# Edge MLP, sorted aggregation, attention and GRU of a graph network

A Trainium2 kernel in raw Bass, and a series of changes to it. Each change is traced through the code, then its result is given.

The kernel runs 32 blocks of 512 edges through a three-layer MLP, with each fp32 operand split into a rounded part and a rest for the matmuls. GpSimd scatters the messages of blocks 0 to 29 by computed row into `sorted_d`, where each of eight sorts has its own region; the sync engine reloads these rows in 30 chunks, and TensorE sums them with one-hot matrices. The last two blocks are summed directly without the scatter. A node phase of dense layers, norms, attention over heads and a GRU follows, in buffers that reuse the SBUF bytes of the edge phase. Every engine has its own instruction stream, and explicit semaphores with running counts order the hand-overs between engines and their reuse of bytes and PSUM banks.

## The inputs

The reference program's inputs, by name, type and shape:

~~~text
x: float32 [512, 256]
src: int32 [16384]
dst: int32 [16384]
edge_attr_512: float32 [16384, 512]
L0_gnn_m0_w: float32 [512, 256]
L0_gnn_m0_b: float32 [256]
L0_gnn_m1_w: float32 [256, 256]
L0_gnn_m1_b: float32 [256]
L0_gnn_m2_w: float32 [256, 256]
L0_gnn_m2_b: float32 [256]
L0_gnn_d0_w: float32 [256, 1024]
L0_gnn_d0_b: float32 [1024]
L0_gnn_d1_w: float32 [1024, 1024]
L0_gnn_d1_b: float32 [1024]
L0_gnn_d2_w: float32 [1024, 256]
L0_gnn_d2_b: float32 [256]
L0_gnn_ln1_g: float32 [256]
L0_gnn_ln1_b: float32 [256]
L0_gnn_ln2_g: float32 [256]
L0_gnn_ln2_b: float32 [256]
L1_gnn_Wq: float32 [256, 256]
L1_gnn_Wk: float32 [256, 256]
L1_gnn_Wv: float32 [256, 256]
L1_gnn_O_w: float32 [256, 256]
L1_gnn_O_b: float32 [256]
L1_gnn_ln1_w: float32 [256]
L1_gnn_ln1_b: float32 [256]
L1_gnn_f1_w: float32 [256, 512]
L1_gnn_f1_b: float32 [512]
L1_gnn_f2_w: float32 [512, 256]
L1_gnn_f2_b: float32 [256]
L1_gnn_ln2_w: float32 [256]
L1_gnn_ln2_b: float32 [256]
L1_gnn_gru_w_ih: float32 [256, 768]
L1_gnn_gru_w_hh: float32 [256, 768]
L1_gnn_gru_b_ih: float32 [768]
L1_gnn_gru_b_hh: float32 [768]
~~~

## The kernel

This version passes the check below. Parts that the changes do not touch are left out, as marked.

~~~python
from contextlib import ExitStack
import concourse.bass as bass
from concourse import mybir
F32 = mybir.dt.float32
F32R = mybir.dt.float32r
BF16 = mybir.dt.bfloat16
FP16 = mybir.dt.float16
I32 = mybir.dt.int32
ALU = mybir.AluOpType
ACT = mybir.ActivationFunctionType
AX_X = mybir.AxisListType.X
P = 128
N = 512
H = 256
E = 16384
EIN = 512
D = 1024
HEADS = 8
DH = H // HEADS
BLK = 512
TB = BLK // P
NBLK = E // BLK
KE = EIN // P
KH = H // P
KD = D // P
NC = N // P
LN_EPS = 1e-5
PACK_BITS = 12
DIRECT = (NBLK - 2, NBLK - 1)
SORT_BLOCKS = (4,) * 6 + (3,) * 2
SORTS = len(SORT_BLOCKS)
SORT_FIRST = tuple(sum(SORT_BLOCKS[:s]) for s in range(SORTS))
COLS_SORT = max(SORT_BLOCKS) * TB
TILES = COLS_SORT + NC - 1
CHUNK = 5
SORT_TILES = tuple(n * TB + NC - 1 for n in SORT_BLOCKS)
CHUNKS = [(s, c, min(CHUNK, SORT_TILES[s] - c * CHUNK)) for s in range(SORTS) for c in range(-(-SORT_TILES[s] // CHUNK))]
NQ = len(CHUNKS)
COUNT_AFTER = (6, 13, 20, 26)
COUNTS = len(COUNT_AFTER) + 1
ROW = H + 3
RSQRT_SEED = 0x5F3759DF - (1 << 22)
COLS = {}
_at = 0
for _name, _n in (("m0_b", KH), ("m1_b", KH), ("ln1_g", KH), ("ln1_b", KH), ("d0_b", KD), ("d1_b", KD),
                  ("t_ln1_w", KH), ("t_ln1_b", KH), ("f1_b", 4), ("t_ln2_w", KH), ("t_ln2_b", KH)):
    COLS[_name] = (_at, _n)
    _at += _n
NCOLS = _at
ROWS = {}
# ... lines 51 to 56 left out
NROWS = _at
def gnn_kernel(nc, x_rows_d, edges_d, src_d, dst_d, w0_d, w1_d, w2_d, m2b_d, cols_d, rows_d, d0_d, d1_d, d2_d,
               wqk_d, wv_d, wo_d, f1_d, f2_d, wih_d, whh_d, out_d):
    ctx = ExitStack()
    with ctx:
        mem = [ctx]
        def sb(name, shape, dt=F32):
            return mem[0].enter_context(nc.sbuf_tensor(name, shape, dt))
        def sem(name):
            return ctx.enter_context(nc.semaphore(name))
# ... lines 67 to 82 left out
        group_at = sb("group_at", [P, NC, SORTS])
        sort_row = sb("sort_row", [P, SORTS])
        group_row = sb("group_row", [P, NC, SORTS])
        tile_no = sb("tile_no", [P, SORTS, TB, CHUNK])
        tile_past = sb("tile_past", [P, 3, SORTS, TB, CHUNK])
        rank = sb("rank", [P, NC, SORTS, COLS_SORT])
        place_f = sb("place_f", [P, SORTS * COLS_SORT])
        place_mem.close()
        mem[0] = ctx
        d1_w = sb("d1_w", [P, KD, D])
        edge_mem = ExitStack()
        mem[0] = edge_mem
        w_raw = sb("w_raw", [P, (KE + 2 * KH) * H])
# ... lines 96 to 131 left out
        def flat(x, par):
            return x[:, par].rearrange("p k e -> p (k e)")
        HALF_X = KE * BLK // 2
# ... lines 135 to 144 left out
        mem[0] = node_mem
        rows = sb("rows", [P, NROWS])
        res = sb("res", [P, NC, H])
        hat = sb("hat", [P, NC, H])
        stats = sb("stats", [P, NC, 6])
        mean_var = sb("mean_var", [P, NC, 2])
        half_var = sb("half_var", [P, NC])
        rstd = sb("rstd", [P, NC])
        sq = sb("sq", [P, NC])
        h_rows = sb("h_rows", [P, NC, H])
        skip = sb("skip", [P, NC, H])
        skip2 = sb("skip2", [P, NC, H])
        xp = sb("xp", [P, NC, H])
        act_T = sb("act_T", [P, KH, N])
        bias_sum = sb("bias_sum", [P, 2, H])
# ... lines 160 to 191 left out
        b_gru_hi = sb("b_gru_hi", [P, 4 * H], F32R)
        b_gru_lo = sb("b_gru_lo", [P, 4 * H], F32R)
        ones = sb("ones", [P, P], F32R)
        cand = sb("cand", [P, NC, H])
        f1_T = sb("f1_T", [P, 4, N])
        wqk_turned = sb("wqk_turned", [P, KH, 2 * H])
        prod = (prod01[:, 0], prod01[:, 1], prod2[:], f1_T[:].rearrange("p k n -> p (k n)"))
        rz = prod01[:, 0].rearrange("p (c n) -> p c n", c=NC)
        one_less_z = prod01[:, 1, 0:NC * H].rearrange("p (c f) -> p c f", c=NC)
        kept = prod01[:, 1, NC * H:].rearrange("p (c f) -> p c f", c=NC)
        second_mem.close()
        node_mem.close()
        mem[0] = ctx
        ps = ctx.enter_context(nc.psum_tensor("ps", [P, 8, 512], F32))
        SUM, CNT = 4, 6
        group_sum = ps[:, SUM:SUM + 2].rearrange("p b (h f) -> p (b h) f", h=2)
        group_cnt = ps[:, CNT:CNT + 2].rearrange("p b (h n) -> p (b h) n", h=2)
        sorted_d = nc.dram_tensor("sorted_rows", (SORTS * TILES * P, ROW), F32, kind="Internal").ap()
        SCORE_BANK, OUT_BANK = (2, 6, 2), (0, 1, 3)
        D0_BANK = (4, 6, 7, 5)
        GRU_BANKS = (0, 4, 6, 0)
        NODE_HALF = (range(0, NC // 2), range(NC // 2, NC))
        NH = N // 2
        HALF = (slice(0, NH), slice(NH, N))
        def col(name, i):
            at, _ = COLS[name]
            return cols[:, at + i:at + i + 1]
        def span(name):
            at, size = ROWS[name]
            return at, at + size
        def row(name, lo=0, n=None):
            at, size = ROWS[name]
            return rows[:, at + lo:at + lo + (n or size)]
        def product_rows(c):
            return ps[:, 4 + c, 0:H]
        def sum_rows(c):
            return group_sum[:, c]
        def turned_bank(half, k):
            return ps[:, 2 + half, k * NH:(k + 1) * NH]
        def row_half(r):
            return r.rearrange("p (a f) -> p a f", a=1).to_broadcast([P, NC // 2, H])
        def bias_row(i):
            return bias_sum[:, i]
        def row_all(name):
            return row(name).rearrange("p (a f) -> p a f", a=1).to_broadcast([P, NC, H])
# ... lines 237 to 246 left out
        x_hi_done, x_lo_done = sem("x_hi_done"), sem("x_lo_done")
        l0_done, l1_done, l2_done = sem("l0_done"), sem("l1_done"), sem("l2_done")
        gelu0, gelu1, gelu2 = sem("gelu0"), sem("gelu1"), sem("gelu2")
        gelu0_hi, gelu1_hi = sem("gelu0_hi"), sem("gelu1_hi")
        lo0_done, lo1_done = sem("lo0_done"), sem("lo1_done")
        m2_biased, ids_in = sem("m2_biased"), sem("ids_in")
        filled = [sem(f"filled{s}") for s in range(SORTS)]
        scattered = [sem("scattered0"), sem("scattered1")]
        reloaded = [sem("reloaded0"), sem("reloaded1")]
        sorted_hi_done, sorted_ready, sorted_summed = sem("sorted_hi_done"), sem("sorted_ready"), sem("sorted_summed")
        direct_split, direct_hot_done, direct_summed = sem("direct_split"), sem("direct_hot_done"), sem("direct_summed")
        count_out, count_step = sem("count_out"), sem("count_step")
        hat_ready, hat_turned, act_ready = sem("hat_ready"), sem("hat_turned"), sem("act_ready")
# ... lines 260 to 263 left out
        d2w_hi_done, d2w_split = sem("d2w_hi_done"), sem("d2w_split")
        qkv_done, qkv_out = sem("qkv_done"), sem("qkv_out")
        scores_ready, exp_done = sem("scores_ready"), sem("exp_done")
        prod_ready, prod_summed = sem("prod_ready"), sem("prod_summed")
        x1_out, x1_ready, gathered = sem("x1_out"), sem("x1_ready"), sem("gathered")
        rz_weights = sem("rz_weights")
        wqk_ready = sem("wqk_ready")
        bias_sums, b_hi_done, b_split = sem("bias_sums"), sem("b_hi_done"), sem("b_split")
        o_done, f1_done, f1_relu, f2_done = sem("o_done"), sem("f1_done"), sem("f1_relu"), sem("f2_done")
        gru_done, rz_sig = sem("gru_done"), sem("rz_sig")
        cand_ready, cand_tanh = sem("cand_ready"), sem("cand_tanh")
        out_ready, out_stored = sem("out_ready"), sem("out_stored")
        dve_step = sem("dve_step")
        W = [slice(g * KH * H, (g + 1) * KH * H) for g in range(4)]
        K_HALF = (slice(0, KE // 2), slice(KE // 2, KE))
        block = ctx.enter_context(nc.Block())
        def wait(eng, s, value):
            if not isinstance(value, int) or value > 0:
                eng.wait_ge(s, value)
        LAG_PREP, LAG_SUM = 5, 6
        COUNTS_OUT_AT = tuple(q + LAG_SUM + 1 for q in COUNT_AFTER[:-1])
        def bank_x(b):
            return 2 + b % 2
        def bank_y(b):
            return 3 - b % 2
        def last_of_sort(q):
            return q + 1 == NQ or CHUNKS[q + 1][0] != CHUNKS[q][0]
        def place_of(b, t):
            sort = max(s for s in range(SORTS) if SORT_FIRST[s] <= b)
            return sort * COLS_SORT + (b - SORT_FIRST[sort]) * TB + t
        @block.sync
        def _(sp):
            def load_x(b):
                wait(sp, x_lo_done, 2 * (b - 1))
                sp.dma_start(x_raw[:, b % 2].rearrange("p k e -> p (k e)"), edges_d[b]).then_inc(x_loaded[b % 2], 16)
            def fill(s):
                rows_s = sorted_d[s * TILES * P:(s * TILES + SORT_TILES[s]) * P].rearrange("(t p) f -> p t f", p=P)
                all_rows = no_edge[:].rearrange("p (a f) -> p a f", a=1).to_broadcast([P, SORT_TILES[s], ROW])
                sp.dma_start(rows_s, all_rows).then_inc(filled[s], 16)
            def reload(q):
                sort, c, n = CHUNKS[q]
                if c == 0:
                    past = SORT_FIRST[sort] + SORT_BLOCKS[sort]
                    for par in range(2):
                        sp.wait_ge(scattered[par], 64 * ((past + 1 - par) // 2))
                if q >= 2:
                    sp.wait_ge(sorted_ready, q - 1)
                at = (sort * TILES + CHUNK * c) * P
                sp.dma_start(sorted_raw[:, q % 2, 0:n], sorted_d[at:at + n * P].rearrange("(t p) f -> p t f", p=P)
                             ).then_inc(reloaded[q % 2], 16)
            for g, (ws, ks) in enumerate(zip(W[:2], K_HALF)):
                sp.dma_start(w_raw[:, ws], w0_d[:, ws]).then_inc(w_loaded[g], 16)
                sp.dma_start(x_raw[:, 0, ks].rearrange("p k e -> p (k e)"),
                             edges_d[0][:, ks.start * BLK:ks.stop * BLK]).then_inc(x0_loaded[g], 16)
            sp.dma_start(w_raw[:, W[2]], w1_d).then_inc(w_loaded[2], 16)
            sp.dma_start(w_raw[:, W[3]], w2_d).then_inc(w_loaded[3], 16)
            load_x(1)
            load_x(2)
            sp.wait_ge(consts, 1)
            fill(0)
            for b in range(NBLK):
                if b + 3 < NBLK:
                    load_x(b + 3)
                if b % 4 == 1 and b // 4 + 1 < SORTS:
                    fill(b // 4 + 1)
                if b == NBLK - 6:
                    sp.dma_start(x_rows[:].rearrange("p c f -> p (c f)"), x_rows_d).then_inc(early_loaded, 16)
                    sp.dma_start(d0_w[:].rearrange("p a b -> p (a b)"), d0_d).then_inc(early_loaded, 16)
                    sp.wait_ge(placed, 1)
                    sp.dma_start(d1_w[:].rearrange("p a b -> p (a b)"), d1_d).then_inc(early_loaded, 16)
                if b >= LAG_PREP - 1:
                    reload(b - LAG_PREP + 1)
            for q in range(NBLK - LAG_PREP + 1, NQ):
                reload(q)
            sp.wait_ge(direct_summed, len(DIRECT))
            sp.wait_ge(count_step, 1 + 4 * COUNTS)
            sp.dma_start(rows[:], rows_d.to_broadcast([P, NROWS])).then_inc(rows_loaded, 16)
            sp.wait_ge(d0_done, 2 * KD)
            sp.dma_start(d2_w, d2_d.rearrange("p (a b) -> p a b", b=H)).then_inc(d2_loaded, 16)
            sp.wait_ge(d1_done, KD)
            for dst, src in ((wqk, wqk_d), (wv, wv_d), (w_ih, wih_d), (w_hh, whh_d), (wo, wo_d), (f1_w, f1_d), (f2_w, f2_d)):
                sp.dma_start(dst[:].rearrange("p a b -> p (a b)"), src).then_inc(second_loaded, 16)
            for c in range(NC):
                sp.wait_ge(out_ready, c + 1)
                sp.dma_start(out_d[c], hat[:, c]).then_inc(out_stored, 16)
            sp.wait_ge(out_stored, 16 * NC)
        SECOND = 16 * 7
        @block.gpsimd
        def _(pool):
            pool.iota(iota_i[:], [[1, N]], base=0, channel_multiplier=0)
            pool.memset(group_hot[:], 0.0)
            pool.memset(no_edge[:], -1.0).then_inc(consts, 1)
            pool.memset(all_ones[:], 1.0).then_inc(ident_zero, 1)
            pool.memset(no_weight[:], 0.0)
            pool.memset(ident[:], 0.0).then_inc(ident_zero, 1)
            pool.wait_ge(ident_zero, 2)
            pool.affine_select(out=before_me[:], in_=all_ones[:], compare_op=ALU.is_gt, fill=0.0, base=0,
                               pattern=[[1, P]], channel_multiplier=-1)
            pool.affine_select(out=ident[:], in_=ident[:], compare_op=ALU.not_equal, fill=1.0, base=0,
                               pattern=[[-1, P]], channel_multiplier=1).then_inc(ident_ready, 1)
            pool.iota(sort_row[:], [[TILES * P, SORTS]], base=0, channel_multiplier=0,
                      allow_small_or_imprecise_dtypes=True)
            pool.iota(tile_no[:], [[0, SORTS], [CHUNK, TB], [1, CHUNK]], base=0, channel_multiplier=0,
                      allow_small_or_imprecise_dtypes=True).then_inc(consts, 1)
            pool.memset(count[:], 0.0).then_inc(count_step, 1)
            for b in range(DIRECT[0]):
                if b >= 2:
                    pool.wait_ge(scattered[b % 2], 64 * (b // 2))
                if b == 0:
                    pool.wait_ge(placed, 1)
                pool.tensor_copy(m2[:, b % 2, :, H:ROW], edge_id[:, b * TB:(b + 1) * TB]).then_inc(ids_in, 1)
                if b in SORT_FIRST:
                    pool.wait_ge(filled[SORT_FIRST.index(b)], 16)
                pool.wait_ge(ids_in, b + 1)
                for t in range(TB):
                    pool.wait_ge(gelu2, 2 * b + t // 2 + 1)
                    at = place_of(b, t)
                    pool.indirect_dma_start(out=sorted_d, out_offset=bass.IndirectOffsetOnAxis(ap=place[:, at:at + 1], axis=0),
                                            in_=m2[:, b % 2, t], in_offset=None).then_inc(scattered[b % 2], 16)
            pool.wait_ge(rows_loaded, 16)
            for i, (norm_bias, bias) in enumerate((("ln1_b", "d2_b"), ("t_ln1_b", "f2_b"))):
                pool.tensor_tensor(bias_sum[:, i], row(norm_bias), row(bias), ALU.add).then_inc(bias_sums, 2)
            pool.wait_ge(second_loaded, SECOND)
            pool.tensor_tensor(w_rz[:], w_ih[:, :, 0:2 * H], w_hh[:, :, 0:2 * H], ALU.add).then_inc(rz_weights, 1)
            one = slice(0, 1)
            ih, hh = rows[one, slice(*span("b_ih"))], rows[one, slice(*span("b_hh"))]
            pool.tensor_tensor(b_gru[one, 0:2 * H], ih[:, 0:2 * H], hh[:, 0:2 * H], ALU.add).then_inc(bias_sums, 1)
            pool.tensor_copy(b_gru[one, 2 * H:3 * H], ih[:, 2 * H:3 * H]).then_inc(bias_sums, 1)
            pool.tensor_copy(b_gru[one, 3 * H:4 * H], hh[:, 2 * H:3 * H]).then_inc(bias_sums, 1)
        @block.scalar
        def _(act):
            act.dma_start(src_i[:], src_d).then_inc(idx_loaded, 16)
            act.dma_start(dst_i[:], dst_d).then_inc(idx_loaded, 16)
            act.dma_start(cols[:], cols_d).then_inc(cols_loaded, 16)
            act.dma_start(m2b[:], m2b_d[:, 0:H].to_broadcast([P, H])).then_inc(m2b_loaded, 16)
            def round_x(b):
                for h in range(2):
                    if h == 0:
                        act.wait_ge(x_loaded[b % 2], 16 * ((b + 1) // 2))
                        wait(act, l0_done, 2 * (b - 1))
                    nc.scalar.activation(x_hi[:, b % 2, K_HALF[h]], x_raw[:, b % 2, K_HALF[h]],
                                         ACT.Copy).then_inc(x_hi_done, 1)
            def gelu(done, out_hi, bank, bias, rest_done, rests, hi_signal, signal, b, m):
                act.wait_ge(done, 2 * b + m + 1)
                nc.scalar.activation(out_hi[:, m], ps[:, bank], ACT.Gelu, bias=col(bias, m)).then_inc(hi_signal, 1)
                wait(act, rest_done, rests)
                nc.scalar.activation(m_out[:, m], ps[:, bank], ACT.Gelu, bias=col(bias, m)).then_inc(signal, 1)
            def gelu_0(b, m):
                gelu(l0_done, m0_hi, (1, bank_x(b - 1))[m], "m0_b", lo1_done, 2 * (b - 1) + m + 1, gelu0_hi, gelu0, b, m)
            def gelu_1(b, m):
                gelu(l1_done, m1_hi, (0, bank_x(b))[m], "m1_b", lo0_done, 2 * b + m + 1, gelu1_hi, gelu1, b, m)
            def gelu_2(b, h):
# ... lines 416 to 421 left out
                if b in DIRECT:
                    i = DIRECT.index(b)
                    act.wait_ge(x_lo_done, 2 * DIRECT[0] + 2)
                    act.wait_ge(l0_done, 2 * b + 2)
                    last = nc.scalar.activation(direct_hi[i][:, two], rows_in, ACT.Gelu)
                last.then_inc(gelu2, 1)
            def round_sorted(q):
                _, _, n = CHUNKS[q]
                act.wait_ge(reloaded[q % 2], 16 * (q // 2 + 1))
                wait(act, sorted_summed, q - 1)
                nc.scalar.activation(sorted_hi[:, q % 2, 0:n], sorted_raw[:, q % 2, 0:n, 0:H],
                                     ACT.Copy).then_inc(sorted_hi_done, 1)
            def counts_out(s):
                if s < COUNTS - 2:
                    act.wait_ge(sorted_summed, COUNT_AFTER[s] + 1)
                else:
                    act.wait_ge(direct_summed, s - COUNTS + 3)
                if s < COUNTS - 1:
                    wait(act, count_step, 1 + 4 * s)
                into = packed if s < COUNTS - 1 else packed_last
                for r in range(2):
                    nc.scalar.activation(into[:, r], ps[:, CNT + r], ACT.Copy).then_inc(count_out, 1)
# ... lines 444 to 488 left out
            def round_d1w(m):
                if m >= 2:
                    act.wait_ge(d1_done, m - 1)
                nc.scalar.activation(d1w_hi[:, m % 2], d1_w[:, :, m * P:(m + 1) * P], ACT.Copy).then_inc(d1w_hi_done, 1)
            def gelu_split_out(i, out, bias, hi):
                if i >= 4:
                    act.wait_ge(gelu_split, i - 3)
                nc.scalar.activation(d_T[:, i % 4, 0:hi.shape[-1]], out, ACT.Gelu, bias=bias)
                nc.scalar.activation(hi, out, ACT.Gelu, bias=bias).then_inc(gelu_out, 1)
# ... lines 498 to 516 left out
            def qkv(c):
                act.wait_ge(qkv_done, c + 1)
                nc.scalar.activation(qk_rows[:, c], ps[:, c % 2], ACT.Copy).then_inc(qkv_out, 1)
                nc.scalar.activation(v_rows[:, c], ps[:, 4 + c % 2, 0:H], ACT.Copy).then_inc(qkv_out, 1)
            act.wait_ge(second_loaded, SECOND)
            act.wait_ge(d2_done, NC)
            nc.scalar.activation(wqk_turned[:].rearrange("p k (t d h) -> p (k t) d h", t=2, h=HEADS),
                                 wqk[:].rearrange("p k (t h d) -> p (k t) d h", t=2, h=HEADS),
                                 ACT.Copy).then_inc(wqk_ready, 1)
            def exponential(c, at):
                act.wait_ge(scores_ready, at)
                nc.scalar.activation(probs[:, c], probs[:, c], ACT.Exp, scale=float(DH) ** -0.5).then_inc(exp_done, 1)
            def sums_out(c, at):
                act.wait_ge(prod_summed, at)
                nc.scalar.activation(x1[:, c], ps[:, OUT_BANK[c], 0:H], ACT.Copy).then_inc(x1_out, 1)
            affine(0, None, None)
            qkv(0)
# ... lines 534 to 543 left out
            sums_out(2, 6)
            act.wait_ge(bias_sums, 7)
            nc.scalar.activation(b_gru_hi[0:1], b_gru[0:1], ACT.Copy).then_inc(b_hi_done, 1)
            for half in range(2):
                affine(half, None, None)
# ... lines 549 to 569 left out
        def _(dve):
            def rest_x(b, h):
                dve.wait_ge(x_hi_done, 2 * b + h + 1)
                ks = K_HALF[h]
                nc.vector.tensor_tensor(x_lo[:, b % 2, ks], x_raw[:, b % 2, ks], x_hi[:, b % 2, ks].bitcast(F32),
                                        ALU.subtract).then_inc(x_lo_done, 1)
            def rest_w(g):
                dve.wait_ge(w_hi_done, g + 1)
                nc.vector.tensor_tensor(w_lo[:, W[g]], w_raw[:, W[g]], w_hi[:, W[g]].bitcast(F32),
                                        ALU.subtract).then_inc(w_split, 1)
            idx_steps = [0]
            def idx(ins):
                idx_steps[0] += 1
                ins.then_inc(idx_step, 1)
            def idx_wait():
                dve.wait_ge(idx_step, idx_steps[0])
            GROUP, LOCAL, FAR, NEAR = range(4)
            def group_edges():
# ... lines 588 to 591 left out
                idx(nc.vector.tensor_scalar(part_i[:, NEAR], dst_i[:], 2 * P - 1, None, ALU.bitwise_and))
                dve.wait_ge(consts, 1)
                idx_wait()
                for size in sorted(set(SORT_BLOCKS), reverse=True):
                    sorts = [s for s in range(SORTS) if SORT_BLOCKS[s] == size]
# ... lines 597 to 609 left out
            def place_edges():
                totals = ps[:, CNT].rearrange("p (g s c) -> p g s c", g=NC, s=SORTS)
                ranks = ps[:, CNT + 1].rearrange("p (g s c) -> p g s c", g=NC, s=SORTS)
                dve.wait_ge(ranked, 1)
                dve.wait_ge(consts, 2)
                idx(nc.vector.tensor_reduce(group_n[:], totals, AX_X, ALU.add))
                idx_wait()
                idx(nc.vector.tensor_scalar(group_i[:], group_n[:], float(P - 1), None, ALU.add))
                idx_wait()
                idx(nc.vector.tensor_scalar(group_i[:], group_i[:], 7, None, ALU.logical_shift_right))
                idx_wait()
                idx(nc.vector.tensor_scalar(group_at[:, 0], group_i[:, 0], 0.0, None, ALU.mult))
                idx(nc.vector.tensor_copy(group_at[:, 1], group_i[:, 0]))
                idx_wait()
                for g in (2, 3):
                    idx(nc.vector.tensor_tensor(group_at[:, g], group_at[:, g - 1], group_i[:, g - 1], ALU.add))
                    idx_wait()
                one = slice(0, 1)
                for g in (1, 2, 3):
# ... lines 629 to 631 left out
                idx(nc.vector.scalar_tensor_tensor(group_row[:], group_at[:], float(P), row_s, ALU.mult, ALU.add))
                idx_wait()
                idx(nc.vector.tensor_tensor(tile_past[one, 0], tile_past[one, 0], tile_past[one, 1], ALU.add))
                first = group_row[:].rearrange("p g (s a) -> p g s a", a=1).to_broadcast([P, NC, SORTS, COLS_SORT])
                idx(nc.vector.tensor_tensor(rank[:], ranks, first, ALU.add))
                idx_wait()
                idx(nc.vector.tensor_tensor(tile_group[one], tile_past[one, 0], tile_past[one, 2], ALU.add))
                idx(nc.vector.tensor_tensor(rank[:], rank[:], group_hot[:, :, :, COLS_SORT - 1:], ALU.mult))
                idx_wait()
                idx(nc.vector.tensor_reduce(place_f[:], rank[:].rearrange("p g s c -> p (s c) g"), AX_X, ALU.add))
                idx_wait()
                nc.vector.tensor_copy(place[:], place_f[:]).then_inc(placed, 1)
            def rest(hi, lo, signal, done, b, m):
                dve.wait_ge(signal, 2 * b + m + 1)
                nc.vector.tensor_tensor(lo[:, m], m_out[:, m], hi[:, m].bitcast(F32), ALU.subtract).then_inc(done, 1)
            def rest_0(b, m):
                rest(m0_hi, m0_lo, gelu0, lo0_done, b, m)
            def rest_1(b, m):
                rest(m1_hi, m1_lo, gelu1, lo1_done, b, m)
            def biased(b, h):
                dve.wait_ge(l2_done, 2 * b + h + 1)
                wait(dve, gelu2, 2 * b + h - 1)
                two = [P, 2, H]
                nc.vector.tensor_tensor(m2_in[:, h].rearrange("p (t f) -> p t f", t=2),
                                        ps[:, (bank_y(b), 0)[h]].rearrange("p (t f) -> p t f", t=2),
                                        m2b[:].rearrange("p (a f) -> p a f", a=1).to_broadcast(two), ALU.add).then_inc(m2_biased, 1)
            def hot_src(q):
                _, _, n = CHUNKS[q]
                dve.wait_ge(reloaded[q % 2], 16 * (q // 2 + 1))
                wait(dve, sorted_summed, q - 1)
                every = iota[:, 0:P].rearrange("p (a n) -> p a n", a=1).to_broadcast([P, n, P])
                local = sorted_raw[:, q % 2, 0:n, H:H + 1].to_broadcast([P, n, P])
                nc.vector.tensor_tensor(src_hot[:, q % 2, 0:n], every, local, ALU.is_equal)
            def hot_dst(q, t):
                _, _, n = CHUNKS[q]
                if t < n:
                    near, unit = (sorted_raw[:, q % 2, t, H + i:H + i + 1] for i in (1, 2))
                    nc.vector.tensor_scalar(pack_hot[:, q % 2, t], iota[:, 0:2 * P], near, unit, ALU.is_equal, ALU.mult)
            def rest_sorted(q):
                _, _, n = CHUNKS[q]
                dve.wait_ge(sorted_hi_done, q + 1)
                nc.vector.tensor_tensor(sorted_lo[:, q % 2, 0:n], sorted_raw[:, q % 2, 0:n, 0:H],
                                        sorted_hi[:, q % 2, 0:n].bitcast(F32), ALU.subtract).then_inc(sorted_ready, 1)
            def direct_hots(i):
                dve.wait_ge(l0_done, 2 * DIRECT[0] + 2)
                dve.wait_ge(x_lo_done, 2 * NBLK)
                for t in range(TB):
                    at = i * TB + t
                    nc.vector.tensor_scalar(direct_hot[i][:, t], iota[:], direct_src[:, at:at + 1], None, ALU.is_equal)
                    near, unit = (edge_id[:, DIRECT[i] * TB + t, j:j + 1] for j in (1, 2))
                    nc.vector.tensor_scalar(direct_pack[i][:, t], iota[:, 0:2 * P], near, unit, ALU.is_equal,
                                            ALU.mult).then_inc(direct_hot_done, 1)
            def rest_direct(b, h):
                i, two = DIRECT.index(b), slice(2 * h, 2 * h + 2)
                dve.wait_ge(gelu2, 2 * b + h + 1)
                nc.vector.tensor_tensor(direct_lo[i][:, two], m2[:, b % 2, two, 0:H], direct_hi[i][:, two].bitcast(F32),
                                        ALU.subtract).then_inc(direct_split, 1)
            def add_counts(s, r, far):
                dve.wait_ge(count_out, 2 * s + r + 1)
# ... lines 691 to 695 left out
                else:
                    idx(nc.vector.tensor_scalar(field, source[:, r], (1 << PACK_BITS) - 1, None, ALU.bitwise_and))
                idx_wait()
                into = count[:, 2 * r:2 * r + 2, far * H:(far + 1) * H]
                nc.vector.tensor_tensor(into, into, field.rearrange("p (g n) -> p g n", g=2), ALU.add).then_inc(count_step, 1)
# ... lines 701 to 738 left out
            def prepare(q):
                hot_src(q)
                for t in range(CHUNK):
                    hot_dst(q, t)
                rest_sorted(q)
# ... lines 744 to 756 left out
            steps = [0]
            def step(ins):
                steps[0] += 1
                ins.then_inc(dve_step, 1)
                return steps[0]
            def link(ins):
                dve.wait_ge(dve_step, step(ins))
            def moments(chunks):
                cs = slice(chunks[0], chunks[-1] + 1)
                for c in chunks:
                    ins = nc.vector.bn_aggr(mean_var[:, c], stats[:, c])
                link(ins)
                link(nc.vector.tensor_scalar(half_var[:, cs], mean_var[:, cs, 1], LN_EPS, 0.5, ALU.add, ALU.mult))
                link(nc.vector.tensor_scalar(rstd[:, cs].bitcast(I32), half_var[:, cs].bitcast(I32), -0.5,
                                             float(RSQRT_SEED), ALU.mult, ALU.add))
                for _ in range(3):
                    for c in chunks:
                        one = slice(c, c + 1)
                        ins = nc.vector.scalar_tensor_tensor(sq[:, one], rstd[:, one], half_var[:, one], rstd[:, one],
                                                             ALU.mult, ALU.mult)
                    link(ins)
                    link(nc.vector.scalar_tensor_tensor(rstd[:, cs], sq[:, cs], 1.5, rstd[:, cs], ALU.subtract, ALU.mult,
                                                        reverse0=True))
            def normed(src, out, c):
                return nc.vector.tensor_scalar(out[:, c], src[:, c], mean_var[:, c, 0:1], rstd[:, c:c + 1],
                                               ALU.subtract, ALU.mult)
            def sums_and_stats(chunks, done, product, add):
                written = []
                for c in chunks:
                    dve.wait_ge(done, c + 1)
                    written.append(step(nc.vector.tensor_tensor(res[:, c], product(c), add[:, c], ALU.add)))
                for c, at in zip(chunks, written):
                    dve.wait_ge(dve_step, at)
                    ins = nc.vector.bn_stats(stats[:, c], res[:, c])
                link(ins)
            def norm(half, done, product, add):
                sums_and_stats(NODE_HALF[half], done, product, add)
                moments(NODE_HALF[half])
                hats_written(half, lambda c: normed(res, hat, c))
            hats = [0]
            def hats_written(half, one):
                for c in NODE_HALF[half]:
                    one(c).then_inc(hat_ready, 1)
                hats[0] += len(NODE_HALF[half])
            def rows_after(half, weight, bias, add, hat_count):
                dve.wait_ge(hat_ready, hat_count)
                cs = slice(2 * half, 2 * half + 2)
                out = skip if add else h_rows
                link(nc.vector.tensor_tensor(out[:, cs], hat[:, cs], row_half(row(weight)), ALU.mult))
                nc.vector.tensor_tensor(out[:, cs], out[:, cs], row_half(add if add else row(bias)), ALU.add).then_inc(skip_ready, 1)
                skips[0] += 1
            skips = [0]
            def rest_d1w(m):
                dve.wait_ge(d1w_hi_done, m + 1)
                nc.vector.tensor_tensor(d1w_lo[:, m % 2], d1_w[:, :, m * P:(m + 1) * P], d1w_hi[:, m % 2].bitcast(F32),
                                        ALU.subtract).then_inc(d1w_split, 1)
            def rest_gelu(i, n, hi, lo):
                dve.wait_ge(gelu_out, i + 1)
                nc.vector.tensor_tensor(lo, d_T[:, i % 4, 0:n], hi.bitcast(F32), ALU.subtract).then_inc(gelu_split, 1)
            dve.wait_ge(direct_summed, len(DIRECT))
            dve.wait_ge(early_loaded, 48)
            for half in range(2):
# ... lines 819 to 834 left out
            for m in range(KD):
# ... lines 836 to 841 left out
                if m == 5:
                    dve.wait_ge(rows_loaded, 16)
                    dve.wait_ge(bias_sums, 4)
                    for half in range(2):
                        rows_after(half, "ln1_g", None, bias_row(0), hats[0])
                    link(nc.vector.tensor_tensor(skip2[:], x_rows[:], row_all("ln2_b"), ALU.add))
                if m in (3, 4):
                    dve.wait_ge(d2w_hi_done, m - 2)
                    ks = slice((m - 3) * 4, (m - 3) * 4 + 4)
                    nc.vector.tensor_tensor(d2w_lo[:, ks], d2_w[:, ks], d2w_hi[:, ks].bitcast(F32),
                                            ALU.subtract).then_inc(d2w_split, 1)
            dve.wait_ge(skip_ready, skips[0])
            def between_norms(chunks):
                marks = [step(nc.vector.scalar_tensor_tensor(res[:, c], res[:, c], mean_var[:, c, 0:1], row("ln2_g"),
                                                             ALU.subtract, ALU.mult)) for c in chunks]
# ... lines 857 to 870 left out
            between_norms(NODE_HALF[1])
            moments(NODE_HALF[1])
            hats_written(1, lambda c: normed(res, xp, c))
            pairs = [P, HEADS, HEADS, DH]
            score_pairs = [P, DH, HEADS, HEADS]
            def score_products(c):
                dve.wait_ge(qkv_out, 2 * c + 2)
                q = qk_rows[:, c, 0:H].rearrange("p (d h a) -> p d h a", h=HEADS, a=1).to_broadcast(score_pairs)
                k = qk_rows[:, c, H:2 * H].rearrange("p (d a g) -> p d a g", a=1, g=HEADS).to_broadcast(score_pairs)
                view = prod[c].rearrange("p (d h g) -> p d h g", h=HEADS, g=HEADS)
                return nc.vector.tensor_tensor(view, q, k, ALU.mult)
            def scores(c, at):
                dve.wait_ge(prod_summed, at)
                part_sums = ps[:, SCORE_BANK[c], 0:H].rearrange("p (d r) -> p r d", d=4)
                link(nc.vector.tensor_reduce(probs[:, c].rearrange("p h g -> p (h g)"), part_sums, AX_X, ALU.add))
            def each_g(t, c):
                return t[:, c * HEADS:(c + 1) * HEADS].rearrange("p (r a) -> p r a", a=1).to_broadcast([P, HEADS, HEADS])
            def less_top(c):
                link(nc.vector.tensor_reduce(top[:, c * HEADS:(c + 1) * HEADS], probs[:, c], AX_X, ALU.max))
                nc.vector.tensor_tensor(probs[:, c], probs[:, c], each_g(top, c), ALU.subtract).then_inc(scores_ready, 1)
            def softmax(c, at):
                dve.wait_ge(exp_done, at)
                one = slice(c * HEADS, (c + 1) * HEADS)
                link(nc.vector.tensor_reduce(total[:, one], probs[:, c], AX_X, ALU.add))
                link(nc.vector.reciprocal(total[:, one], total[:, one]))
                link(nc.vector.tensor_tensor(probs[:, c], probs[:, c], each_g(total, c), ALU.mult))
            def out_products(c):
                sm = probs[:, c].rearrange("p h (g a) -> p g h a", a=1).to_broadcast(pairs)
                v = v_rows[:, c].rearrange("p (g a d) -> p g a d", a=1, g=HEADS).to_broadcast(pairs)
                nc.vector.tensor_tensor(prod[c].rearrange("p (g h d) -> p g h d", h=HEADS, g=HEADS), sm, v,
                                        ALU.mult).then_inc(prod_ready, 1)
            score_products(0).then_inc(prod_ready, 1)
            score_products(1).then_inc(prod_ready, 1)
            for c in range(2):
                scores(c, c + 1)
                less_top(c)
                softmax(c, c + 1)
                if c == 0:
# ... lines 909 to 932 left out
            nc.vector.tensor_scalar(ones[0:1], ident[0:1], 0.0, 1.0, ALU.mult, ALU.add)
            nc.vector.tensor_tensor(b_gru_lo[0:1], b_gru[0:1], b_gru_hi[0:1].bitcast(F32), ALU.subtract).then_inc(b_split, 1)
            for half in range(2):
                dve.wait_ge(gathered, half + 1)
# ... lines 937 to 945 left out
            def candidate_in(c):
                dve.wait_ge(rz_sig, c + 1)
                bank = GRU_BANKS[c] + 1
                at = step(nc.vector.tensor_tensor(cand[:, c], ps[:, bank, H:2 * H], rz[:, c, 0:H], ALU.mult))
                kept_at = step(nc.vector.tensor_tensor(kept[:, c], h_rows[:, c], rz[:, c, H:2 * H], ALU.mult))
                dve.wait_ge(dve_step, at)
                nc.vector.tensor_tensor(cand[:, c], cand[:, c], ps[:, bank, 0:H], ALU.add).then_inc(cand_ready, 1)
                dve.wait_ge(dve_step, kept_at)
                link(nc.vector.tensor_tensor(kept[:, c], kept[:, c], xp[:, c], ALU.add))
            def gru_out(c):
                dve.wait_ge(cand_tanh, c + 1)
                link(nc.vector.tensor_tensor(res[:, c], one_less_z[:, c], cand[:, c], ALU.mult))
                link(nc.vector.tensor_tensor(res[:, c], res[:, c], kept[:, c], ALU.add))
                step(nc.vector.bn_stats(stats[:, c], res[:, c]))
            def last_norm(half):
                dve.wait_ge(dve_step, steps[0])
                moments(NODE_HALF[half])
                for c in NODE_HALF[half]:
                    normed(res, hat, c).then_inc(out_ready, 1)
# ... lines 965 to 973 left out
        def _(pe):
            def w(n, k, m, part):
                at = ((0, KE, KE + KH)[n] + k) * H
                return part[:, at + m * P:at + (m + 1) * P]
            def passes(a_hi, a_lo, b_hi, b_lo):
                return (a_hi, b_hi), (a_hi, b_lo), (a_lo, b_hi)
# ... lines 980 to 1041 left out
            def clear(bank):
                nc.tensor.matmul(ps[:, bank], no_weight[:], iota[:], start=True, stop=True, skip_group_check=True)
            def sum_sorted(q):
                sort, c, n = CHUNKS[q]
                if q == 0:
                    pe.wait_ge(placed, 1)
                    clear(SUM)
                    clear(SUM + 1)
                if q == 0 or q - 1 in COUNT_AFTER:
                    if q:
                        pe.wait_ge(count_out, 2 * COUNT_AFTER.index(q - 1) + 2)
                    clear(CNT)
                    clear(CNT + 1)
# ... lines 1055 to 1080 left out
            def keep_warm(products, bank):
                for _ in range(products):
                    nc.tensor.matmul(ps[:, bank, 0:P], ident[:], ident[:], start=True, stop=True)
# ... lines 1084 to 1116 left out
            def to_columns(weights, chunks, m, rhs, half, out):
                for k in range(chunks):
                    last = nc.tensor.matmul(out, weights[:, k, m * P:(m + 1) * P], rhs[:, k, HALF[half]], start=(k == 0),
                                            stop=(k == chunks - 1))
                return last
            def to_rows(lhs, chunks, weights, half, done):
                for c in NODE_HALF[half]:
                    for k in range(chunks):
                        last = nc.tensor.matmul(product_rows(c), lhs[:, k, c * P:(c + 1) * P], weights[:, k],
                                                start=(k == 0), stop=(k == chunks - 1))
                    last.then_inc(done, 1)
# ... lines 1128 to 1175 left out
            def add_up(c, bank):
                sums[0] += 1
                pe.wait_ge(prod_ready, sums[0])
                for j in range(HEADS):
                    last = nc.tensor.matmul(ps[:, bank, 0:H], ident[:], prod[c][:, j * H:(j + 1) * H],
                                            start=(j == 0), stop=(j == HEADS - 1))
                last.then_inc(prod_summed, 1)
# ... lines 1183 to 1252 left out
def kernel(**inputs):
# ... lines 1254 to 1257 left out
    def chunked(w):
        return np.ascontiguousarray(w.reshape(-1, P, w.shape[1]).transpose(1, 0, 2).reshape(P, -1))
# ... lines 1260 to 1283 left out
    aps = [nc.dram_tensor(f"in_{n}_dram", v.shape, mybir.dt.from_np(v.dtype), kind="ExternalInput").ap() for n, v in data]
    out = nc.dram_tensor("out_dram", (NC, P, H), F32, kind="ExternalOutput").ap()
# ... lines 1286 to 1289 left out
~~~

## The check

Each version is built for the chip and then run in the instruction-level simulator with its race detector on. The run must end, and the outputs must be finite and agree with the reference within bounds. A version can fail by a data race (a PSUM bank conflict among them), a semaphore race, a deadlock, NaN or inf, wrong values, a read of memory that it has not written, or a refusal by the build. The simulator fills memory that was never written with NaN and refuses most reads of bytes that still belong to an earlier tile.

## Change 1, to the kernel above

This one passes the check and is taken as given; some later changes start from it.

~~~diff
--- before.py
+++ after.py
@@ -148,9 +148,9 @@
         hat = sb("hat", [P, NC, H])
         stats = sb("stats", [P, NC, 6])
         mean_var = sb("mean_var", [P, NC, 2])
-        half_var = sb("half_var", [P, NC])
         rstd = sb("rstd", [P, NC])
-        sq = sb("sq", [P, NC])
+        var_eps = sb("var_eps", [P, NC])
+        minus_half = sb("minus_half", [P, NC])
         h_rows = sb("h_rows", [P, NC, H])
         skip = sb("skip", [P, NC, H])
         skip2 = sb("skip2", [P, NC, H])
@@ -274,6 +274,7 @@
         cand_ready, cand_tanh = sem("cand_ready"), sem("cand_tanh")
         out_ready, out_stored = sem("out_ready"), sem("out_stored")
         dve_step = sem("dve_step")
+        var_ready, rstd_ready, halves = sem("var_ready"), sem("rstd_ready"), sem("halves")
         W = [slice(g * KH * H, (g + 1) * KH * H) for g in range(4)]
         K_HALF = (slice(0, KE // 2), slice(KE // 2, KE))
         block = ctx.enter_context(nc.Block())
@@ -380,9 +381,23 @@
                     at = place_of(b, t)
                     pool.indirect_dma_start(out=sorted_d, out_offset=bass.IndirectOffsetOnAxis(ap=place[:, at:at + 1], axis=0),
                                             in_=m2[:, b % 2, t], in_offset=None).then_inc(scattered[b % 2], 16)
+            norms = [0]
+            def inverse_std(chunks):
+                norms[0] += 1
+                cs = slice(chunks[0], chunks[-1] + 1)
+                pool.wait_ge(var_ready, norms[0])
+                pool.tensor_tensor(rstd[:, cs], var_eps[:, cs], minus_half[:, cs], ALU.pow).then_inc(rstd_ready, 1)
+            pool.wait_ge(direct_summed, len(DIRECT))
+            pool.memset(minus_half[:], -0.5).then_inc(halves, 1)
+            pool.wait_ge(halves, 1)
+            inverse_std(NODE_HALF[0])
+            inverse_std(NODE_HALF[1])
             pool.wait_ge(rows_loaded, 16)
             for i, (norm_bias, bias) in enumerate((("ln1_b", "d2_b"), ("t_ln1_b", "f2_b"))):
                 pool.tensor_tensor(bias_sum[:, i], row(norm_bias), row(bias), ALU.add).then_inc(bias_sums, 2)
+            inverse_std(NODE_HALF[0])
+            inverse_std(range(NC))
+            inverse_std(NODE_HALF[1])
             pool.wait_ge(second_loaded, SECOND)
             pool.tensor_tensor(w_rz[:], w_ih[:, :, 0:2 * H], w_hh[:, :, 0:2 * H], ALU.add).then_inc(rz_weights, 1)
             one = slice(0, 1)
@@ -390,6 +405,9 @@
             pool.tensor_tensor(b_gru[one, 0:2 * H], ih[:, 0:2 * H], hh[:, 0:2 * H], ALU.add).then_inc(bias_sums, 1)
             pool.tensor_copy(b_gru[one, 2 * H:3 * H], ih[:, 2 * H:3 * H]).then_inc(bias_sums, 1)
             pool.tensor_copy(b_gru[one, 3 * H:4 * H], hh[:, 2 * H:3 * H]).then_inc(bias_sums, 1)
+            for _ in ("o", "f2", "out"):
+                for half in range(2):
+                    inverse_std(NODE_HALF[half])
         @block.scalar
         def _(act):
             act.dma_start(src_i[:], src_d).then_inc(idx_loaded, 16)
@@ -766,17 +784,10 @@
                 for c in chunks:
                     ins = nc.vector.bn_aggr(mean_var[:, c], stats[:, c])
                 link(ins)
-                link(nc.vector.tensor_scalar(half_var[:, cs], mean_var[:, cs, 1], LN_EPS, 0.5, ALU.add, ALU.mult))
-                link(nc.vector.tensor_scalar(rstd[:, cs].bitcast(I32), half_var[:, cs].bitcast(I32), -0.5,
-                                             float(RSQRT_SEED), ALU.mult, ALU.add))
-                for _ in range(3):
-                    for c in chunks:
-                        one = slice(c, c + 1)
-                        ins = nc.vector.scalar_tensor_tensor(sq[:, one], rstd[:, one], half_var[:, one], rstd[:, one],
-                                                             ALU.mult, ALU.mult)
-                    link(ins)
-                    link(nc.vector.scalar_tensor_tensor(rstd[:, cs], sq[:, cs], 1.5, rstd[:, cs], ALU.subtract, ALU.mult,
-                                                        reverse0=True))
+                nc.vector.tensor_scalar(var_eps[:, cs], mean_var[:, cs, 1], LN_EPS, None, ALU.add).then_inc(var_ready, 1)
+                norms[0] += 1
+                dve.wait_ge(rstd_ready, norms[0])
+            norms = [0]
             def normed(src, out, c):
                 return nc.vector.tensor_scalar(out[:, c], src[:, c], mean_var[:, c, 0:1], rstd[:, c:c + 1],
                                                ALU.subtract, ALU.mult)
~~~

## Change 2, on top of change 1

~~~diff
--- before.py
+++ after.py
@@ -39,7 +39,6 @@
 COUNT_AFTER = (6, 13, 20, 26)
 COUNTS = len(COUNT_AFTER) + 1
 ROW = H + 3
-RSQRT_SEED = 0x5F3759DF - (1 << 22)
 COLS = {}
 _at = 0
 for _name, _n in (("m0_b", KH), ("m1_b", KH), ("ln1_g", KH), ("ln1_b", KH), ("d0_b", KD), ("d1_b", KD),
@@ -398,13 +397,6 @@
             inverse_std(NODE_HALF[0])
             inverse_std(range(NC))
             inverse_std(NODE_HALF[1])
-            pool.wait_ge(second_loaded, SECOND)
-            pool.tensor_tensor(w_rz[:], w_ih[:, :, 0:2 * H], w_hh[:, :, 0:2 * H], ALU.add).then_inc(rz_weights, 1)
-            one = slice(0, 1)
-            ih, hh = rows[one, slice(*span("b_ih"))], rows[one, slice(*span("b_hh"))]
-            pool.tensor_tensor(b_gru[one, 0:2 * H], ih[:, 0:2 * H], hh[:, 0:2 * H], ALU.add).then_inc(bias_sums, 1)
-            pool.tensor_copy(b_gru[one, 2 * H:3 * H], ih[:, 2 * H:3 * H]).then_inc(bias_sums, 1)
-            pool.tensor_copy(b_gru[one, 3 * H:4 * H], hh[:, 2 * H:3 * H]).then_inc(bias_sums, 1)
             for _ in ("o", "f2", "out"):
                 for half in range(2):
                     inverse_std(NODE_HALF[half])
@@ -910,6 +902,14 @@
                 v = v_rows[:, c].rearrange("p (g a d) -> p g a d", a=1, g=HEADS).to_broadcast(pairs)
                 nc.vector.tensor_tensor(prod[c].rearrange("p (g h d) -> p g h d", h=HEADS, g=HEADS), sm, v,
                                         ALU.mult).then_inc(prod_ready, 1)
+            dve.wait_ge(second_loaded, SECOND)
+            dve.wait_ge(d2_done, NC)
+            nc.vector.tensor_tensor(w_rz[:], w_ih[:, :, 0:2 * H], w_hh[:, :, 0:2 * H], ALU.add).then_inc(rz_weights, 1)
+            one = slice(0, 1)
+            ih, hh = rows[one, slice(*span("b_ih"))], rows[one, slice(*span("b_hh"))]
+            nc.vector.tensor_tensor(b_gru[one, 0:2 * H], ih[:, 0:2 * H], hh[:, 0:2 * H], ALU.add).then_inc(bias_sums, 1)
+            nc.vector.tensor_copy(b_gru[one, 2 * H:3 * H], ih[:, 2 * H:3 * H]).then_inc(bias_sums, 1)
+            nc.vector.tensor_copy(b_gru[one, 3 * H:4 * H], hh[:, 2 * H:3 * H]).then_inc(bias_sums, 1)
             score_products(0).then_inc(prod_ready, 1)
             score_products(1).then_inc(prod_ready, 1)
             for c in range(2):
~~~

The change moves the sums into `w_rz` and `b_gru` from the GpSimd engine to the Vector engine, ahead of `score_products(0)`, and drops `RSQRT_SEED`. Two things are to be checked: whether `bias_sums` still reaches 4 and 7 only after the writes its waiters need, and whether the new waits on `second_loaded` and `d2_done` can be met and cover every operand and destination.

On GpSimd two adds into `bias_sum` remain, each with `then_inc(bias_sums, 2)`, which makes 4. The three `b_gru` writes on the Vector engine add 1 each, which makes 7. The wait `dve.wait_ge(bias_sums, 4)` at `m == 5` stands ahead of those three in the same Vector program, so only the two GpSimd adds can satisfy it. `act.wait_ge(bias_sums, 7)` needs all five increments, so `b_gru` is complete when `b_gru_hi` is made from it.

`second_loaded` gets seven loads of 16, equal to `SECOND` = 112, and covers `w_ih` and `w_hh`. `rows` is covered by `dve.wait_ge(rows_loaded, 16)` earlier in the Vector program. The destinations were written behind these same two semaphores in the version it starts from, and `d2_done` is added.

The next Vector instruction, `score_products(0)`, waits for `qkv_out` at 2. The Scalar engine raises that in `qkv(0)`, after its own waits for `SECOND` and for `d2_done` at `NC`. The new waits therefore ask for nothing that this point did not already need.

Verdict: it passes the check.

Result: the version passed the check.

## Change 3, to the kernel above

~~~diff
--- before.py
+++ after.py
@@ -36,6 +36,7 @@
 SORT_TILES = tuple(n * TB + NC - 1 for n in SORT_BLOCKS)
 CHUNKS = [(s, c, min(CHUNK, SORT_TILES[s] - c * CHUNK)) for s in range(SORTS) for c in range(-(-SORT_TILES[s] // CHUNK))]
 NQ = len(CHUNKS)
+PADS = NC - 1
 COUNT_AFTER = (6, 13, 20, 26)
 COUNTS = len(COUNT_AFTER) + 1
 ROW = H + 3
@@ -86,6 +87,12 @@
         tile_no = sb("tile_no", [P, SORTS, TB, CHUNK])
         tile_past = sb("tile_past", [P, 3, SORTS, TB, CHUNK])
         rank = sb("rank", [P, NC, SORTS, COLS_SORT])
+        pad_place = sb("pad_place", [P, SORTS, PADS], I32)
+        pad_no = sb("pad_no", [P, 1, SORTS, PADS])
+        pad_row = sb("pad_row", [P, SORTS, PADS])
+        pad_past = sb("pad_past", [P, PADS, SORTS, PADS])
+        pad_n = sb("pad_n", [P, SORTS, PADS])
+        before_n = sb("before_n", [P, PADS, SORTS])
         place_f = sb("place_f", [P, SORTS * COLS_SORT])
         place_mem.close()
         mem[0] = ctx
@@ -250,7 +257,7 @@
         gelu0_hi, gelu1_hi = sem("gelu0_hi"), sem("gelu1_hi")
         lo0_done, lo1_done = sem("lo0_done"), sem("lo1_done")
         m2_biased, ids_in = sem("m2_biased"), sem("ids_in")
-        filled = [sem(f"filled{s}") for s in range(SORTS)]
+        padded = sem("padded")
         scattered = [sem("scattered0"), sem("scattered1")]
         reloaded = [sem("reloaded0"), sem("reloaded1")]
         sorted_hi_done, sorted_ready, sorted_summed = sem("sorted_hi_done"), sem("sorted_ready"), sem("sorted_summed")
@@ -296,16 +303,13 @@
             def load_x(b):
                 wait(sp, x_lo_done, 2 * (b - 1))
                 sp.dma_start(x_raw[:, b % 2].rearrange("p k e -> p (k e)"), edges_d[b]).then_inc(x_loaded[b % 2], 16)
-            def fill(s):
-                rows_s = sorted_d[s * TILES * P:(s * TILES + SORT_TILES[s]) * P].rearrange("(t p) f -> p t f", p=P)
-                all_rows = no_edge[:].rearrange("p (a f) -> p a f", a=1).to_broadcast([P, SORT_TILES[s], ROW])
-                sp.dma_start(rows_s, all_rows).then_inc(filled[s], 16)
             def reload(q):
                 sort, c, n = CHUNKS[q]
                 if c == 0:
                     past = SORT_FIRST[sort] + SORT_BLOCKS[sort]
                     for par in range(2):
                         sp.wait_ge(scattered[par], 64 * ((past + 1 - par) // 2))
+                    sp.wait_ge(padded, 16 * PADS * (sort + 1))
                 if q >= 2:
                     sp.wait_ge(sorted_ready, q - 1)
                 at = (sort * TILES + CHUNK * c) * P
@@ -319,13 +323,9 @@
             sp.dma_start(w_raw[:, W[3]], w2_d).then_inc(w_loaded[3], 16)
             load_x(1)
             load_x(2)
-            sp.wait_ge(consts, 1)
-            fill(0)
             for b in range(NBLK):
                 if b + 3 < NBLK:
                     load_x(b + 3)
-                if b % 4 == 1 and b // 4 + 1 < SORTS:
-                    fill(b // 4 + 1)
                 if b == NBLK - 6:
                     sp.dma_start(x_rows[:].rearrange("p c f -> p (c f)"), x_rows_d).then_inc(early_loaded, 16)
                     sp.dma_start(d0_w[:].rearrange("p a b -> p (a b)"), d0_d).then_inc(early_loaded, 16)
@@ -363,6 +363,10 @@
                                pattern=[[-1, P]], channel_multiplier=1).then_inc(ident_ready, 1)
             pool.iota(sort_row[:], [[TILES * P, SORTS]], base=0, channel_multiplier=0,
                       allow_small_or_imprecise_dtypes=True)
+            pool.iota(pad_no[:], [[0, 1], [0, SORTS], [P, PADS]], base=0, channel_multiplier=1,
+                      allow_small_or_imprecise_dtypes=True)
+            pool.iota(pad_row[:], [[TILES * P, SORTS], [P, PADS]], base=0, channel_multiplier=1,
+                      allow_small_or_imprecise_dtypes=True)
             pool.iota(tile_no[:], [[0, SORTS], [CHUNK, TB], [1, CHUNK]], base=0, channel_multiplier=0,
                       allow_small_or_imprecise_dtypes=True).then_inc(consts, 1)
             pool.memset(count[:], 0.0).then_inc(count_step, 1)
@@ -372,8 +376,10 @@
                 if b == 0:
                     pool.wait_ge(placed, 1)
                 pool.tensor_copy(m2[:, b % 2, :, H:ROW], edge_id[:, b * TB:(b + 1) * TB]).then_inc(ids_in, 1)
-                if b in SORT_FIRST:
-                    pool.wait_ge(filled[SORT_FIRST.index(b)], 16)
+                for i in range(2 * b, min(2 * b + 2, PADS * SORTS)):
+                    rows_at = pad_place[:, i // PADS, i % PADS:i % PADS + 1]
+                    pool.indirect_dma_start(out=sorted_d, out_offset=bass.IndirectOffsetOnAxis(ap=rows_at, axis=0),
+                                            in_=no_edge[:], in_offset=None).then_inc(padded, 16)
                 pool.wait_ge(ids_in, b + 1)
                 for t in range(TB):
                     pool.wait_ge(gelu2, 2 * b + t // 2 + 1)
@@ -640,7 +646,29 @@
                 idx_wait()
                 idx(nc.vector.tensor_reduce(place_f[:], rank[:].rearrange("p g s c -> p (s c) g"), AX_X, ALU.add))
                 idx_wait()
-                nc.vector.tensor_copy(place[:], place_f[:]).then_inc(placed, 1)
+                idx(nc.vector.tensor_copy(place[:], place_f[:]))
+                pad_rows()
+            def pad_rows():
+                idx(nc.vector.tensor_copy(before_n[:, 0], group_n[:, 0]))
+                idx_wait()
+                for g in range(1, PADS):
+                    idx(nc.vector.tensor_tensor(before_n[:, g], before_n[:, g - 1], group_n[:, g], ALU.add))
+                    idx_wait()
+                idx(nc.vector.scalar_tensor_tensor(before_n[:], group_at[:, 1:], float(P), before_n[:], ALU.mult, ALU.subtract))
+                idx_wait()
+                each = [P, PADS, SORTS, PADS]
+                limit = before_n[:].rearrange("p g (s a) -> p g s a", a=1).to_broadcast(each)
+                rows_in = group_n[:, 1:].rearrange("p g (s a) -> p g s a", a=1).to_broadcast(each)
+                idx(nc.vector.tensor_tensor(pad_past[:], pad_no[:].to_broadcast(each), limit, ALU.is_ge))
+                idx(nc.vector.tensor_tensor(pad_row[:], pad_row[:],
+                                            group_n[:, 0].rearrange("p (s a) -> p s a", a=1).to_broadcast([P, SORTS, PADS]),
+                                            ALU.add))
+                idx_wait()
+                idx(nc.vector.tensor_tensor(pad_past[:], pad_past[:], rows_in, ALU.mult))
+                idx_wait()
+                idx(nc.vector.tensor_reduce(pad_n[:], pad_past[:].rearrange("p g s k -> p s k g"), AX_X, ALU.add))
+                idx_wait()
+                nc.vector.tensor_tensor(pad_place[:], pad_row[:], pad_n[:], ALU.add).then_inc(placed, 1)
             def rest(hi, lo, signal, done, b, m):
                 dve.wait_ge(signal, 2 * b + m + 1)
                 nc.vector.tensor_tensor(lo[:, m], m_out[:, m], hi[:, m].bitcast(F32), ALU.subtract).then_inc(done, 1)
~~~

The change drops the `fill` DMAs and scatters `no_edge` only to the computed pad rows in `pad_place`, counted on one semaphore, `padded`. Two things are to be checked: whether `padded` at `16 * PADS * (sort + 1)` means that this sort's own pad scatters have landed, and whether every read of `pad_place` ends before the load of `d1_w` can overwrite its bytes.

`PADS` is 3, so 24 pad scatters leave GpSimd, two per block in blocks 0 to 11. Sort s owns i = 3s to 3s + 2, and its last one leaves in block (3s + 2) // 2: block 1 for sort 0, block 11 for sort 7. The last edge blocks of those sorts are 3 and 29. `padded` is shared, so 48 alone does not name three scatters.

`reload` also waits for `scattered` on both parities. Block b + 2 starts only after block b's 64, so those counts are exact. The Trainium skill's page "DMA: Bandwidth & Descriptors" states that all 16 engines post for a GpSimd DMA, and that an engine's increment lands after all its earlier writes. The sort's pads were issued earlier, so they have landed. In `pad_rows`, `pad_row` starts pad k of a sort at row k + `group_n[:, 0]` of its region, and `pad_past` adds the size of each later group that has k or fewer pads ahead of it, so the pads take the rows that the edges leave; in a sort of four blocks, 2048 edges plus 384 pads fill the 2432 rows read.

The load of `d1_w` stands at b = 26, behind `reload(20)`, which opens sort 5 and waits for 64 * 12 = 768 on both parities, blocks 0 to 23. All 24 pad scatters precede block 12, so every index in `pad_place` has been read.

Verdict: it passes the check.

Result: the version passed the check.

## Change 4, on top of change 3

~~~diff
--- before.py
+++ after.py
@@ -257,7 +257,7 @@
         gelu0_hi, gelu1_hi = sem("gelu0_hi"), sem("gelu1_hi")
         lo0_done, lo1_done = sem("lo0_done"), sem("lo1_done")
         m2_biased, ids_in = sem("m2_biased"), sem("ids_in")
-        padded = sem("padded")
+        padded = [sem(f"padded{s}") for s in range(SORTS)]
         scattered = [sem("scattered0"), sem("scattered1")]
         reloaded = [sem("reloaded0"), sem("reloaded1")]
         sorted_hi_done, sorted_ready, sorted_summed = sem("sorted_hi_done"), sem("sorted_ready"), sem("sorted_summed")
@@ -309,7 +309,7 @@
                     past = SORT_FIRST[sort] + SORT_BLOCKS[sort]
                     for par in range(2):
                         sp.wait_ge(scattered[par], 64 * ((past + 1 - par) // 2))
-                    sp.wait_ge(padded, 16 * PADS * (sort + 1))
+                    sp.wait_ge(padded[sort], 16 * PADS)
                 if q >= 2:
                     sp.wait_ge(sorted_ready, q - 1)
                 at = (sort * TILES + CHUNK * c) * P
@@ -329,7 +329,8 @@
                 if b == NBLK - 6:
                     sp.dma_start(x_rows[:].rearrange("p c f -> p (c f)"), x_rows_d).then_inc(early_loaded, 16)
                     sp.dma_start(d0_w[:].rearrange("p a b -> p (a b)"), d0_d).then_inc(early_loaded, 16)
-                    sp.wait_ge(placed, 1)
+                    for s in range(SORTS):
+                        sp.wait_ge(padded[s], 16 * PADS)
                     sp.dma_start(d1_w[:].rearrange("p a b -> p (a b)"), d1_d).then_inc(early_loaded, 16)
                 if b >= LAG_PREP - 1:
                     reload(b - LAG_PREP + 1)
@@ -379,7 +380,7 @@
                 for i in range(2 * b, min(2 * b + 2, PADS * SORTS)):
                     rows_at = pad_place[:, i // PADS, i % PADS:i % PADS + 1]
                     pool.indirect_dma_start(out=sorted_d, out_offset=bass.IndirectOffsetOnAxis(ap=rows_at, axis=0),
-                                            in_=no_edge[:], in_offset=None).then_inc(padded, 16)
+                                            in_=no_edge[:], in_offset=None).then_inc(padded[i // PADS], 16)
                 pool.wait_ge(ids_in, b + 1)
                 for t in range(TB):
                     pool.wait_ge(gelu2, 2 * b + t // 2 + 1)
~~~

The change splits `padded` into one semaphore per sort and makes the load of `d1_w` wait for all of them in place of `placed`. Two things are to be checked: whether the waits before `d1_w` can be met without later sync-engine work and cover every read of `pad_place`, and whether `padded[sort]` at `16 * PADS` means that all pad scatters of that sort have landed.

The 24 pad scatters are issued in blocks 0 to 11 of the GpSimd loop. The load of `d1_w` stands at b = 26 in the sync engine's loop, after `reload(20)` and `reload(21)`. `reload(20)` opens sort 5 and has waited for 64 * 12 = 768 on both `scattered` semaphores, so GpSimd has already gone through block 23. All pad scatters are issued by then, and the eight new waits need no later sync-engine work.

They name every sort, so all 24 reads of `pad_place` are over. `placed` is still implied: the first pad scatter stands behind `pool.wait_ge(placed, 1)`, and the Vector engine raises that on its last placement instruction, after `idx_wait()` has covered the earlier ones. The other bytes of the placement phase are therefore free too.

`then_inc(padded[i // PADS], 16)` gives each semaphore exactly three scatters, 3 * 16 = 48 in total. The wait for `16 * PADS` is that total, so no increment of another sort can stand in, and 48 means that all three have landed. `reload` waits for its own sort's semaphore.

Verdict: it passes the check.

Result: the version passed the check.

## Change 5, on top of change 4

~~~diff
--- before.py
+++ after.py
@@ -329,8 +329,7 @@
                 if b == NBLK - 6:
                     sp.dma_start(x_rows[:].rearrange("p c f -> p (c f)"), x_rows_d).then_inc(early_loaded, 16)
                     sp.dma_start(d0_w[:].rearrange("p a b -> p (a b)"), d0_d).then_inc(early_loaded, 16)
-                    for s in range(SORTS):
-                        sp.wait_ge(padded[s], 16 * PADS)
+                    sp.wait_ge(placed, 1)
                     sp.dma_start(d1_w[:].rearrange("p a b -> p (a b)"), d1_d).then_inc(early_loaded, 16)
                 if b >= LAG_PREP - 1:
                     reload(b - LAG_PREP + 1)
~~~

The change makes the load of `d1_w` wait for `placed` instead of for every `padded[s]`. Two things are to be checked: whether the waits that remain ahead of that load order it after every pad scatter's read of `pad_place`, those of the last sorts included, and whether each `reload` still follows the landing of its sort's pad rows in `sorted_d`.

At b = 26 the sync engine has issued `reload(0)` to `reload(21)`. Sorts 0 to 5 have four chunks each, so these include the first chunks of sorts 0 to 5, and `padded[0]` to `padded[5]` have been awaited at 48. The pads of sorts 6 and 7 are i = 18 to 23, issued in blocks 9 to 11.

`reload(20)`, the first chunk of sort 5, has waited for 768 on both `scattered` semaphores, which are the edge scatters of blocks 0 to 23. Those of blocks 12 to 23 were issued after every pad scatter. The Trainium skill's page "DMA: Bandwidth & Descriptors" states that all 16 engines post for such a DMA and that each increment lands after that engine's earlier writes. The last pads have therefore landed, and their indices were read before. `placed` orders the Vector engine's placement work ahead of the load as well.

Each `reload` with c = 0 still has `sp.wait_ge(padded[sort], 16 * PADS)`. Three scatters raise that semaphore by 16 each, so 48 is its full total and the sort's pad rows are in `sorted_d`.

Verdict: it passes the check.

Result: the version passed the check.

## Change 6, on top of change 1

~~~diff
--- before.py
+++ after.py
@@ -39,7 +39,6 @@
 COUNT_AFTER = (6, 13, 20, 26)
 COUNTS = len(COUNT_AFTER) + 1
 ROW = H + 3
-RSQRT_SEED = 0x5F3759DF - (1 << 22)
 COLS = {}
 _at = 0
 for _name, _n in (("m0_b", KH), ("m1_b", KH), ("ln1_g", KH), ("ln1_b", KH), ("d0_b", KD), ("d1_b", KD),
@@ -405,9 +404,6 @@
             pool.tensor_tensor(b_gru[one, 0:2 * H], ih[:, 0:2 * H], hh[:, 0:2 * H], ALU.add).then_inc(bias_sums, 1)
             pool.tensor_copy(b_gru[one, 2 * H:3 * H], ih[:, 2 * H:3 * H]).then_inc(bias_sums, 1)
             pool.tensor_copy(b_gru[one, 3 * H:4 * H], hh[:, 2 * H:3 * H]).then_inc(bias_sums, 1)
-            for _ in ("o", "f2", "out"):
-                for half in range(2):
-                    inverse_std(NODE_HALF[half])
         @block.scalar
         def _(act):
             act.dma_start(src_i[:], src_d).then_inc(idx_loaded, 16)
~~~

The change removes the unused-looking constant `RSQRT_SEED` and the final GpSimd loop of `inverse_std` calls for "o", "f2" and "out". Two things are to be checked: whether each wait on `rstd_ready` in `moments` still has an `inverse_std` call that satisfies it, and whether no remaining line reads `RSQRT_SEED`.

`moments` is the only raiser of `var_ready`, by 1 per call. In the version it starts from, GpSimd makes eleven `inverse_std` calls, which wait for `var_ready` at 1 to 11. That version ends, so the Vector program makes at least eleven `moments` calls, and this diff alters no Vector line.

Five `inverse_std` calls remain: two ahead of `pool.wait_ge(rows_loaded, 16)` and three after the `bias_sum` adds. The sixth `moments` call raises `var_ready` to 6 and then stops in `dve.wait_ge(rstd_ready, norms[0])` with 6, while `rstd_ready` ends at 5. By the deleted labels this is the first half of the "o" norm. `norm` calls `hats_written` only after `moments`, so `hat_ready` does not rise for this half and TensorE gets no hats to turn. `out_ready` is raised in `last_norm`, behind a further `moments`, so the sync engine's output loop waits as well. GpSimd has reached the end of its program, and nothing can raise `rstd_ready` to 6.

`RSQRT_SEED` was read only by the Newton lines that `moments` no longer has, so its removal does no harm.

Verdict: it deadlocks.

Result: the version deadlocked.

~~~text
DeadlockException: Deadlock detected!
simulate(): machine quiescent with 64 timeline(s) still parked — deadlock:
  core 0 I-10309: parked on DeviceAcquire { device: Engine { engine: PE, component: WAIT_STAGE }, role: OTHER, parts: DeviceParts { mask: 65535, mode: 0 } }
  core 0 I-10309: parked on SemWait { wait: SyncWait { sync_type: semaphore, id: 158, ant_name: Some("hat_ready"), wait_mode: sem_ge_imm, wait_value: Some(13), wait_reg: None }, receive_overhead_ns: 29 }
  core 0 I-10310: parked on DeviceAcquire { device: Engine { engine: PE, component: WAIT_STAGE }, role: OTHER, parts: DeviceParts { mask: 65535, mode: 0 } }
  core 0 I-10312: parked on DeviceAcquire { device: Engine { engine: PE, component: WAIT_STAGE }, role: OTHER, parts: DeviceParts { mask: 65535, mode: 0 } }
[cut]
~~~

## Change 7, to the kernel above

~~~diff
--- before.py
+++ after.py
@@ -874,7 +874,7 @@
             pairs = [P, HEADS, HEADS, DH]
             score_pairs = [P, DH, HEADS, HEADS]
             def score_products(c):
-                dve.wait_ge(qkv_out, 2 * c + 2)
+                dve.wait_ge(qkv_out, 2 * c + 1)
                 q = qk_rows[:, c, 0:H].rearrange("p (d h a) -> p d h a", h=HEADS, a=1).to_broadcast(score_pairs)
                 k = qk_rows[:, c, H:2 * H].rearrange("p (d a g) -> p d a g", a=1, g=HEADS).to_broadcast(score_pairs)
                 view = prod[c].rearrange("p (d h g) -> p d h g", h=HEADS, g=HEADS)
@@ -895,6 +895,7 @@
                 link(nc.vector.reciprocal(total[:, one], total[:, one]))
                 link(nc.vector.tensor_tensor(probs[:, c], probs[:, c], each_g(total, c), ALU.mult))
             def out_products(c):
+                dve.wait_ge(qkv_out, 2 * c + 2)
                 sm = probs[:, c].rearrange("p h (g a) -> p g h a", a=1).to_broadcast(pairs)
                 v = v_rows[:, c].rearrange("p (g a d) -> p g a d", a=1, g=HEADS).to_broadcast(pairs)
                 nc.vector.tensor_tensor(prod[c].rearrange("p (g h d) -> p g h d", h=HEADS, g=HEADS), sm, v,
~~~

The change lowers the wait on `qkv_out` in `score_products` to `2 * c + 1` and puts the wait for `2 * c + 2` into `out_products`. Two things are to be checked: whether no instruction released by `prod_ready` relies on the copy into `v_rows[:, c]` being over, and whether `qkv_out` at `2 * c + 1` means that `qk_rows[:, c]` is completely written.

`prod_ready` releases `add_up`, which reads `ident` and `prod[c]` and writes one bank in columns `0:H`. The banks meant for it are `SCORE_BANK` = (2, 6, 2) and `OUT_BANK` = (0, 1, 3). The copy into `v_rows[:, c]` reads bank `4 + c % 2`, which is 4 or 5, so an `add_up` that starts during this copy shares neither a buffer nor a bank with it. For chunks 0 to 2 `v_rows` is read in `out_products`, and there the wait for `2 * c + 2` now stands ahead of the read.

`qkv(c)` issues two copies, each with `then_inc(qkv_out, 1)`: first `qk_rows[:, c]`, then `v_rows[:, c]`. The Trainium skill's page "PSUM — Partial Sum Buffer" states that the ScalarE queue is strict FIFO and that engine-attached updates fire on completion. The chunks before c bring 2c, and the next increment belongs to the copy of all 512 columns of `qk_rows[:, c]`. Both operands of `score_products` lie there.

No wait stands between the two copies on the Scalar engine, so the second increment always follows and `out_products` cannot be left waiting.

Verdict: it passes the check.

Result: the version passed the check.
